# A change to a kernel

A Trainium2 kernel in Tile for eight cores. Each change is traced through the code before it is run; then its result is given, and at the end why.

## The inputs

From the reference program:

~~~python
kernel_name = 'mk_cond_resid_d1_seqx_r2_f433bc'
~~~

The reference program's inputs, by name, type and shape, before any split over the cores:

~~~text
x: bfloat16 [16, 512, 512]
cond_1024: bfloat16 [16, 512]
L0_cond_position: bfloat16 [512, 8, 2]
L0_cond_mod_w: bfloat16 [512, 1536]
L0_cond_mod_b: bfloat16 [1536]
L0_cond_w_qkv: bfloat16 [512, 1536]
L0_cond_w_out: bfloat16 [512, 512]
L0_cond_q_norm_w: bfloat16 [32]
L0_cond_k_norm_w: bfloat16 [32]
~~~

## The kernel

This version passes the check below.

~~~python
import concourse.bass as bass
import concourse.tile as tile
from concourse import mybir
from concourse.masks import make_identity
BF, F16, F32 = mybir.dt.bfloat16, mybir.dt.float16, mybir.dt.float32
ALU = mybir.AluOpType
ACTF = mybir.ActivationFunctionType
AX = mybir.AxisListType
EPS = 1e-6
MS = 1.0
MESH = ("core_a", "core_b", "hbm")
def input_shard_spec():
    return {"x": (MESH, None, None), "cond_1024": (MESH, None)}
def kernel(tc, ins, outs):
    nc = tc.nc
    x, cond = ins["x"], ins["cond_1024"]
    pos, mod_w, mod_b = ins["L0_cond_position"], ins["L0_cond_mod_w"], ins["L0_cond_mod_b"]
    w_qkv, w_out = ins["L0_cond_w_qkv"], ins["L0_cond_w_out"]
    qnw, knw = ins["L0_cond_q_norm_w"], ins["L0_cond_k_norm_w"]
    out = outs[0]
    groups = [list(range(8))]
    import contextlib
    with contextlib.ExitStack() as es:
        const = es.enter_context(tc.sbuf_pool(name="const", bufs=1))
        work = es.enter_context(tc.sbuf_pool(name="work", bufs=2))
        rp = es.enter_context(tc.sbuf_pool(name="rp", bufs=3))
        big = es.enter_context(tc.sbuf_pool(name="big", bufs=2))
        ps_g = es.enter_context(tc.psum_pool(name="ps_g", bufs=2))
        ps_s = es.enter_context(tc.psum_pool(name="ps_s", bufs=2))
        ps_t = es.enter_context(tc.psum_pool(name="ps_t", bufs=2))
        nc.scalar.preload_act_table_set("natural_log_exp_and_others")
        c_sb = const.tile([2, 512], BF, name="c_sb")
        nc.sync.dma_start(out=c_sb[:], in_=cond[:, :])
        wrow = const.tile([1, 64], BF, name="wrow")
        nc.scalar.dma_start(out=wrow[:, 0:32], in_=qnw[:].unsqueeze(0))
        nc.scalar.dma_start(out=wrow[:, 32:64], in_=knw[:].unsqueeze(0))
        x_sb = [const.tile([128, 4, 512], BF, name=f"x_sb{b}") for b in range(2)]
        nc.sync.dma_start(out=x_sb[0][:], in_=x[0].rearrange("(t p) d -> p t d", p=128))
        pos_sb = const.tile([128, 4, 8, 2], BF, name="pos_sb")
        nc.scalar.dma_start(out=pos_sb[:], in_=pos.rearrange("(t p) j c -> p t j c", p=128))
        mb_sb = const.tile([1, 1536], BF, name="mb_sb")
        nc.scalar.dma_start(out=mb_sb[:], in_=mod_b[:].unsqueeze(0))
        wq_v = w_qkv.rearrange("(k p) c -> p k c", p=128)
        mw_v = mod_w.rearrange("(k p) c -> p k c", p=128)
        wq_sb = [const.tile([128, 4, 2, 256], BF, name=f"wq_sb{h}") for h in range(2)]
        mw_ss = const.tile([128, 4, 1024], BF, name="mw_ss")
        mw_g = const.tile([128, 4, 512], BF, name="mw_g")
        wv_sb = const.tile([128, 4, 512], BF, name="wv_sb")
        wo_sb = const.tile([128, 4, 512], BF, name="wo_sb")
        for qk in range(2):
            nc.scalar.dma_start(out=wq_sb[0][:, :, qk, :], in_=wq_v[:, :, qk * 512:qk * 512 + 256])
        nc.sync.dma_start(out=mw_ss[:], in_=mw_v[:, :, 0:1024])
        nc.sync.dma_start(out=wv_sb[:], in_=wq_v[:, :, 1024:1536])
        for qk in range(2):
            nc.scalar.dma_start(out=wq_sb[1][:, :, qk, :], in_=wq_v[:, :, qk * 512 + 256:qk * 512 + 512])
        nc.sync.dma_start(out=x_sb[1][:], in_=x[1].rearrange("(t p) d -> p t d", p=128))
        nc.sync.dma_start(out=mw_g[:], in_=mw_v[:, :, 1024:1536])
        nc.sync.dma_start(out=wo_sb[:], in_=w_out.rearrange("(k p) c -> p k c", p=128))
        ident = const.tile([128, 128], F16, name="ident")
        make_identity(nc, ident[:])
        ones2 = const.tile([1, 128], BF, name="ones2")
        nc.vector.memset(ones2[:], 1.0)
        onesf = const.tile([1, 2], F16, name="onesf")
        nc.vector.memset(onesf[:], 1.0)
        eps_t = const.tile([128, 1], F32, name="eps_t")
        nc.vector.memset(eps_t[:], EPS)
        qkr = [const.tile([128, 2, 2, 64, 8], F16, name=f"qkr{t}") for t in range(4)]
        for t in range(4):
            nc.gpsimd.memset(qkr[t][:, :, :, 32:64, :].rearrange("p h i e m -> p (h i) (e m)"), 0.0)
            nc.gpsimd.memset(qkr[t][:, :, :, 32, 4:8], MS)
        vaug = [const.tile([128, 4, 16, 33], F16, name=f"vaug{b}") for b in range(2)]
        for b in range(2):
            nc.gpsimd.memset(vaug[b][:, :, :, 32:33], 1.0)
        w_ps = ps_g.tile([128, 2, 32], F32, name="g")
        nc.tensor.matmul(w_ps[:], lhsT=ones2[:], rhs=wrow[:].rearrange("o (a e) -> o a e", a=2), start=True, stop=True)
        wt = const.tile([128, 2, 32], F32, name="wt")
        nc.vector.tensor_scalar_mul(wt[:, 0, :], w_ps[:, 0, :], 32 ** -0.5)
        nc.vector.tensor_copy(wt[:, 1, :], w_ps[:, 1, :])
        ss = const.tile([128, 8, 2], F32, name="ss")
        sT = const.tile([128, 4, 2], F16, name="sT")
        def mod_path():
            cT_ps = ps_g.tile([128, 4, 2], F32, name="g")
            for k in range(4):
                nc.tensor.matmul(cT_ps[:, k, :], lhsT=c_sb[:, k * 128:(k + 1) * 128], rhs=ident[0:2, 0:2], start=True, stop=True)
            cT = const.tile([128, 8], F32, name="cT")
            nc.vector.tensor_copy(cT[:], cT_ps[:].rearrange("p k b -> p (k b)"))
            e_c = const.tile([128, 8], F32, name="e_c")
            nc.scalar.activation(out=e_c[:], in_=cT[:], func=ACTF.Exp, scale=-1.0)
            nc.vector.tensor_scalar_add(e_c[:], e_c[:], 1.0)
            nc.vector.reciprocal(e_c[:], e_c[:])
            nc.vector.tensor_mul(sT[:].rearrange("p k b -> p (k b)"), e_c[:], cT[:])
            ss_ps = ps_g.tile([128, 8, 2], F32, name="g")
            for c in range(8):
                for k in range(4):
                    nc.tensor.matmul(ss_ps[:, c, :], lhsT=mw_ss[:, k, c * 128:(c + 1) * 128], rhs=sT[:, k, :], start=(k == 0), stop=False)
                nc.tensor.matmul(ss_ps[:, c, :], lhsT=mb_sb[:, c * 128:(c + 1) * 128], rhs=onesf[:], start=False, stop=True)
            nc.vector.tensor_copy(ss[:, 0:4, :], ss_ps[:, 0:4, :])
            nc.vector.tensor_scalar_add(ss[:, 4:8, :], ss_ps[:, 4:8, :], 1.0)
        CA = const.tile([128, 4, 32, 16], F16, name="CA")
        SB = const.tile([128, 4, 16, 16], F16, name="SB")
        cas = const.tile([128, 4, 2, 32], F32, name="cas")
        sbs = const.tile([128, 4, 2, 16], F32, name="sbs")
        wn = const.tile([128, 2, 8], F32, name="wn")
        nc.vector.tensor_scalar_mul(wn[:], wt[:, :, 1:16:2], -1.0)
        for qk in range(2):
            for r in range(2):
                cosb = pos_sb[:, :, :, 0]
                sinb = pos_sb[:, :, :, 1]
                wb = wt[:, qk, r:16:2].unsqueeze(1).to_broadcast([128, 4, 8])
                nc.vector.tensor_mul(cas[:, :, qk, r:16:2], cosb, wb)
                wb2 = (wn[:, qk, :] if r == 0 else wt[:, qk, 0:16:2]).unsqueeze(1).to_broadcast([128, 4, 8])
                nc.vector.tensor_mul(sbs[:, :, qk, r:16:2], sinb, wb2)
            nc.gpsimd.tensor_copy(cas[:, :, qk, 16:32], wt[:, qk, 16:32].unsqueeze(1).to_broadcast([128, 4, 16]))
        for t in range(4):
            for qk in range(2):
                nc.gpsimd.tensor_copy(CA[:, t].rearrange("p e (i m) -> p e i m", i=2)[:, :, :, qk * 4:qk * 4 + 4],
                                      cas[:, t, qk, :].unsqueeze(2).unsqueeze(3).to_broadcast([128, 32, 2, 4]))
                nc.gpsimd.tensor_copy(SB[:, t].rearrange("p e (i m) -> p e i m", i=2)[:, :, :, qk * 4:qk * 4 + 4],
                                      sbs[:, t, qk, :].unsqueeze(2).unsqueeze(3).to_broadcast([128, 16, 2, 4]))
        V, G = nc.vector, nc.gpsimd
        wc = [const.tile([128, 4, 32, 2, 8], F16, name=f"wc{h}") for h in range(2)]
        wm = [const.tile([128, 4, 16], F32, name=f"wm{h}") for h in range(2)]
        def center_mean(h):
            for k in range(4):
                V.tensor_reduce(out=wm[h][:, k, :], in_=wq_sb[h][:, k].rearrange("p a (n e) -> p (a n) e", e=32), op=ALU.add, axis=AX.X)
                if k % 2:
                    yield
            V.tensor_scalar_mul(wm[h][:], wm[h][:], 1.0 / 32)
        def center_sub(h, k, eng):
            eng.tensor_tensor(
                out=wc[h][:, k],
                in0=wq_sb[h][:, k].rearrange("p a c -> p (a c)").rearrange("p (m i e) -> p e i m", i=2, e=32),
                in1=wm[h][:, k, :].rearrange("p (m i) -> p i m", i=2).unsqueeze(1).to_broadcast([128, 32, 2, 8]),
                op=ALU.subtract)
        def center1():
            yield from center_mean(1)
            for k in range(4):
                center_sub(1, k, G)
            yield
        hT = [const.tile([128, 4, 512], F16, name=f"hT{b}") for b in range(2)]
        LNS = {}
        def ln_stats(b):
            mv = work.tile([128, 4, 2], F32, name="mv")
            for t in range(4):
                st = work.tile([128, 6], F32, name="bst")
                V.bn_stats(out=st[:], in_=x_sb[b][:, t, :])
                V.bn_aggr(out=mv[:, t, :], in_=st[:])
                if t % 2:
                    yield
            rs = work.tile([128, 4], F32, name="rs")
            nc.scalar.activation(out=rs[:], in_=mv[:, :, 1], func=ACTF.Ln, bias=eps_t[:])
            nc.scalar.activation(out=rs[:], in_=rs[:], func=ACTF.Exp, scale=-0.5)
            LNS[b] = (mv, rs)
        def ln_xn(b, eng):
            mv, rs = LNS[b]
            xn = work.tile([128, 4, 512], F16, name="xn", bufs=1)
            for t in range(4):
                eng.tensor_scalar(out=xn[:, t, :], in0=x_sb[b][:, t, :], scalar1=mv[:, t, 0:1], scalar2=rs[:, t:t + 1], op0=ALU.subtract, op1=ALU.mult)
            LNS[b] = xn
        def ln_hT(b, act_ks):
            xn = LNS[b]
            for k in range(4):
                tp = ps_g.tile([128, 512], F16, name="g")
                for t in range(4):
                    nc.tensor.transpose(tp[:, t * 128:(t + 1) * 128], xn[:, t, k * 128:(k + 1) * 128], ident[:])
                if k in act_ks:
                    nc.scalar.activation(out=hT[b][:, k, :], in_=tp[:], func=ACTF.Identity, scale=ss[:, 4 + k, b:b + 1], bias=ss[:, k, b:b + 1])
                else:
                    V.tensor_scalar(out=hT[b][:, k, :], in0=tp[:], scalar1=ss[:, 4 + k, b:b + 1], scalar2=ss[:, k, b:b + 1], op0=ALU.mult, op1=ALU.add)
                yield
        def ln1():
            yield from ln_stats(1)
            yield
            ln_xn(1, G)
            yield
        def qk_rope(b, t, h, eng):
            ps = ps_g.tile([128, 512], F32, name="g")
            for k in range(4):
                nc.tensor.matmul(ps[:], lhsT=hT[b][:, k, t * 128:(t + 1) * 128], rhs=wc[h][:, k].rearrange("p e a n -> p (e a n)"), start=(k == 0), stop=(k == 3))
            qf = rp.tile([128, 32, 16], F16, name="qf")
            nc.scalar.copy(out=qf[:].rearrange("p e n -> p (e n)"), in_=ps[:])
            sq = rp.tile([128, 32, 16], BF, name="sq")
            nc.scalar.activation(out=sq[:].rearrange("p e n -> p (e n)"), in_=ps[:], func=ACTF.Square)
            t1 = rp.tile([128, 32, 16], F16, name="t1")
            t2 = rp.tile([128, 8, 2, 16], F16, name="t2")
            sbv = SB[:, t].rearrange("p (j r) n -> p j r n", r=2)
            qv = qf[:, 0:16, :].rearrange("p (j r) n -> p j r n", r=2)
            def rot():
                eng.tensor_mul(t1[:], qf[:], CA[:, t])
                for r in range(2):
                    eng.tensor_mul(t2[:, :, r, :], qv[:, :, 1 - r, :], sbv[:, :, r, :])
                eng.tensor_add(t1[:, 0:16, :], t1[:, 0:16, :], t2[:].rearrange("p j r n -> p (j r) n"))
            if eng is G:
                rot()
            yield
            n = 16
            cur = sq
            while n >= 1:
                nxt = rp.tile([128, n, 16], BF if n > 4 else F32, name=f"sq{n}")
                V.tensor_add(nxt[:], cur[:, 0:n, :], cur[:, n:2 * n, :])
                cur = nxt
                n //= 2
            yield
            rstd = rp.tile([128, 16], F16, name="rstd")
            lnv = rp.tile([128, 16], F32, name="lnv")
            nc.scalar.activation(out=lnv[:], in_=cur[:, 0, :], func=ACTF.Ln, bias=eps_t[:], scale=1.0 / 32)
            nc.scalar.activation(out=rstd[:], in_=lnv[:], func=ACTF.Exp, scale=-0.5)
            if eng is V:
                rot()
            yield
            eng.tensor_mul(qkr[t][:, h, :, 0:32, :], t1[:].rearrange("p e (i m) -> p i e m", i=2),
                           rstd[:].rearrange("p (i m) -> p i m", i=2).unsqueeze(2).to_broadcast([128, 2, 32, 8]))
            yield
        QK = {}
        def qk_T(b, h):
            for pp in range(2):
                for qk in range(2):
                    tl = big.tile([128, 2, 512], F16, name=f"T{h}{qk}{pp}")
                    tp = ps_g.tile([128, 2, 512], F16, name="g")
                    for i in range(2):
                        m = qk * 4 + pp * 2 + i
                        for t in range(4):
                            nc.tensor.transpose(
                                tp[:, i, t * 128:(t + 1) * 128],
                                qkr[t][:, h].rearrange("p i e m -> p (i e) m")[:, :, m],
                                ident[:])
                    V.tensor_copy(tl[:], tp[:])
                    for i in range(2):
                        QK[b, qk, h * 4 + pp * 2 + i] = (tl, i)
                    yield
        def v_proj(b):
            for t in range(4):
                ps = ps_g.tile([128, 512], F32, name="g")
                for k in range(4):
                    nc.tensor.matmul(ps[:], lhsT=hT[b][:, k, t * 128:(t + 1) * 128], rhs=wv_sb[:, k, :], start=(k == 0), stop=(k == 3))
                nc.scalar.copy(out=vaug[b][:, t, :, 0:32], in_=ps[:].rearrange("p (h e) -> p h e", e=32))
                yield
        wob = [const.tile([128, 4, 512], F16, name=f"wob{b}") for b in range(2)]
        def gate(b):
            srep = work.tile([128, 4, 128], F16, name="srep", bufs=1)
            G.tensor_copy(srep[:], sT[:, :, b:b + 1].to_broadcast([128, 4, 128]))
            yield
            ps = ps_g.tile([128, 512], F32, name="g")
            for k in range(4):
                nc.tensor.matmul(ps[:], lhsT=srep[:, k, :], rhs=mw_g[:, k, :], start=(k == 0), stop=False)
            nc.tensor.matmul(ps[:], lhsT=ones2[:], rhs=mb_sb[:, 1024:1536], start=False, stop=True)
            g = work.tile([128, 512], F32, name="gate", bufs=1)
            nc.scalar.copy(out=g[:], in_=ps[:])
            for k in range(4):
                G.tensor_mul(wob[b][:, k, :], wo_sb[:, k, :], g[:])
            yield
        osb = [const.tile([128, 4, 512], F16, name=f"osb{b}") for b in range(2)]
        def score_max(b, pr, qts):
            qT, qi = QK[b, 0, pr]
            kT, ki = QK[b, 1, pr]
            nq = len(qts)
            q0, W = qts[0] * 128, len(qts) * 128
            nm = rp.tile([128, 2, nq], F16, name=f"nm{nq}")
            for j, qt in enumerate(qts):
                s = ps_s.tile([128, 2, 512], F32, name="s")
                for i in range(2):
                    r = slice(64 * i, 64 * i + 64)
                    nc.tensor.matmul(s[:, i, :], lhsT=qT[r, qi, qt * 128:(qt + 1) * 128], rhs=kT[r, ki, :], start=True, stop=True)
                V.tensor_reduce(out=nm[:, :, j], in_=s[:], op=ALU.max, axis=AX.X, negate=True)
                if j < nq - 1:
                    yield
            yield
            mp = ps_g.tile([2 * nq, 128], F16, name="g")
            nc.tensor.transpose(mp[:], nm[:].rearrange("p i j -> p (i j)"), ident[:])
            mr = rp.tile([2 * nq, 128], F16, name=f"mr{nq}")
            nc.scalar.copy(out=mr[:], in_=mp[:])
            for i in range(2):
                nc.sync.dma_start(out=qT[64 * i + 32:64 * i + 33, qi, q0:q0 + W].rearrange("o (j p) -> o j p", p=128), in_=mr[i * nq:(i + 1) * nq, :])
            yield
        def probs_v(b, pr, qts):
            qT, qi = QK[b, 0, pr]
            kT, ki = QK[b, 1, pr]
            nq = len(qts)
            q0, W = qts[0] * 128, len(qts) * 128
            g = 512 // W
            PT = work.tile([128, 4, 2, 512], F16, name="PT")
            for k0 in range(0, 4, g):
                for i in range(2):
                    r = slice(64 * i, 64 * i + 64)
                    st = ps_t.tile([128, g, W], F32, name="st")
                    for u in range(g):
                        nc.tensor.matmul(st[:, u, :], lhsT=kT[r, ki, (k0 + u) * 128:(k0 + u + 1) * 128], rhs=qT[r, qi, q0:q0 + W], start=True, stop=True)
                    nc.scalar.activation(out=PT[:, k0:k0 + g, i, 0:W], in_=st[:], func=ACTF.Exp)
                if k0 + g < 4:
                    yield
            yield
            o = ps_g.tile([128, nq, 2, 33], F32, name="g")
            for j in range(nq):
                for i in range(2):
                    for kt in range(4):
                        nc.tensor.matmul(o[:, j, i, :], lhsT=PT[:, kt, i, j * 128:(j + 1) * 128], rhs=vaug[b][:, kt, pr * 2 + i, :], start=(kt == 0), stop=(kt == 3))
            rr = rp.tile([128, nq, 2], F32, name=f"rr{nq}")
            V.reciprocal(rr[:], o[:, :, :, 32])
            V.tensor_tensor(
                out=osb[b][:, qts[0]:qts[0] + nq, pr * 64:pr * 64 + 64].rearrange("p t (i e) -> p t i e", i=2),
                in0=o[:, :, :, 0:32], in1=rr[:].unsqueeze(3).to_broadcast([128, nq, 2, 32]), op=ALU.mult)
            yield
        def finish(b, qts):
            nq = len(qts)
            y = work.tile([128, nq, 512], BF, name=f"y{nq}", bufs=1)
            for j, t in enumerate(qts):
                tp = ps_g.tile([128, 4, 128], F16, name="g")
                for k in range(4):
                    nc.tensor.transpose(tp[:, k, :], osb[b][:, t, k * 128:(k + 1) * 128], ident[:])
                oT = work.tile([128, 4, 128], F16, name="oT")
                V.tensor_copy(oT[:], tp[:])
                yield
                ps = ps_g.tile([128, 512], F32, name="g")
                for k in range(4):
                    nc.tensor.matmul(ps[:], lhsT=oT[:, k, :], rhs=wob[b][:, k, :], start=(k == 0), stop=(k == 3))
                V.tensor_tensor(out=y[:, j, :], in0=ps[:], in1=x_sb[b][:, t, :], op=ALU.add)
                yield
            ev = big.tile([128, 8, nq, 512], BF, name="ev", bufs=1)
            with tc.collective(replica_groups=groups, shared_outs=[ev[:]], sems=1) as cc:
                (recv,) = cc.sems
                inc = cc.remote_dma_broadcast_einops(ev[:], y[:], remote_sem=recv, repeat="R p t f -> S p R t f")
                cc.wait_inc(recv, inc, acquire=[ev[:]])
            q0 = qts[0] * 128
            for j in range(nq):
                nc.sync.dma_start(
                    out=out[:, q0 + j * 128:q0 + (j + 1) * 128, :].rearrange("(r b) p d -> p b r d", b=2)[:, b],
                    in_=ev[:, :, j, :])
        ALL = [0, 1, 2, 3]
        def run(*gens):
            gens = list(gens)
            while gens:
                for g in list(gens):
                    if next(g, "end") == "end":
                        gens.remove(g)
        def chain(*gens):
            for g in gens:
                yield from g
        def stagger(*gens):
            live = []
            gens = list(gens)
            while gens or live:
                if gens:
                    live.append(gens.pop(0))
                for g in list(live):
                    if next(g, "end") == "end":
                        live.remove(g)
                yield
        ET = mybir.EngineType
        with tc.manual_schedule(engines={ET.PE, ET.Activation, ET.DVE}):
            run(ln_stats(0))
            mod_path()
            run(center_mean(0))
            ln_xn(0, V)
            run(ln_hT(0, (1, 3)))
            for k in range(4):
                center_sub(0, k, G if k == 3 else V)
            run(stagger(*[qk_rope(0, t, 0, V) for t in range(4)]))
            run(qk_T(0, 0))
            run(score_max(0, 0, ALL), v_proj(0))
            units = [(0, pr, ALL) for pr in range(8)] + [(1, pr, [0, 1, 2]) for pr in range(8)] + [(1, pr, [3]) for pr in range(8)]
            fill = {
                0: lambda: [chain(center1(), qk_rope(0, 0, 1, V))],
                1: lambda: [stagger(qk_rope(0, 1, 1, V), qk_rope(0, 2, 1, G))],
                2: lambda: [chain(qk_rope(0, 3, 1, V), qk_T(0, 1))],
                3: lambda: [chain(ln1(), ln_hT(1, (0, 1, 2, 3)))],
                4: lambda: [stagger(qk_rope(1, 0, 0, G), qk_rope(1, 1, 0, V))],
                5: lambda: [stagger(qk_rope(1, 2, 0, G), qk_rope(1, 3, 0, V)), gate(0)],
                6: lambda: [qk_T(1, 0)],
                7: lambda: [v_proj(1), qk_rope(1, 0, 1, G)],
                8: lambda: [stagger(qk_rope(1, 1, 1, V)), finish(0, [0, 1])],
                9: lambda: [stagger(qk_rope(1, 2, 1, G), qk_rope(1, 3, 1, V))],
                10: lambda: [qk_T(1, 1), finish(0, [2, 3])],
                11: lambda: [gate(1)],
                16: lambda: [chain(finish(1, [0, 1]), finish(1, [2]))],
            }
            for n in range(len(units)):
                gs = []
                if n + 1 < len(units):
                    gs.append(score_max(*units[n + 1]))
                gs.append(probs_v(*units[n]))
                gs += fill.get(n, lambda: [])()
                run(*gs)
            run(finish(1, [3]))
~~~

## The check

Each version is built for the chip and then run in the instruction-level simulator with its race detector on. The run must end, and the outputs must be finite and agree with the reference within bounds. A version can fail by a data race, a semaphore race, a deadlock, NaN or inf, wrong values, a read of memory that it has not written, or a refusal by the build. The simulator fills memory that was never written with NaN and refuses most reads of bytes that still belong to an earlier tile. Tile gives a tile its slot at its first write; tiles of one tag take their slots in the order in which the code first writes them, while other ready work may be reordered; a deadlock over slots is found when the kernel is built.

## Change 1, to the kernel above

~~~diff
--- before.py
+++ after.py
@@ -89,6 +89,7 @@
             nc.vector.tensor_scalar_add(e_c[:], e_c[:], 1.0)
             nc.vector.reciprocal(e_c[:], e_c[:])
             nc.vector.tensor_mul(sT[:].rearrange("p k b -> p (k b)"), e_c[:], cT[:])
+        def mod_ss():
             ss_ps = ps_g.tile([128, 8, 2], F32, name="g")
             for c in range(8):
                 for k in range(4):
@@ -101,30 +102,30 @@
         cas = const.tile([128, 4, 2, 32], F32, name="cas")
         sbs = const.tile([128, 4, 2, 16], F32, name="sbs")
         wn = const.tile([128, 2, 8], F32, name="wn")
-        nc.vector.tensor_scalar_mul(wn[:], wt[:, :, 1:16:2], -1.0)
-        for qk in range(2):
-            for r in range(2):
-                cosb = pos_sb[:, :, :, 0]
-                sinb = pos_sb[:, :, :, 1]
-                wb = wt[:, qk, r:16:2].unsqueeze(1).to_broadcast([128, 4, 8])
-                nc.vector.tensor_mul(cas[:, :, qk, r:16:2], cosb, wb)
-                wb2 = (wn[:, qk, :] if r == 0 else wt[:, qk, 0:16:2]).unsqueeze(1).to_broadcast([128, 4, 8])
-                nc.vector.tensor_mul(sbs[:, :, qk, r:16:2], sinb, wb2)
-            nc.gpsimd.tensor_copy(cas[:, :, qk, 16:32], wt[:, qk, 16:32].unsqueeze(1).to_broadcast([128, 4, 16]))
-        for t in range(4):
+        def tables():
+            nc.vector.tensor_scalar_mul(wn[:], wt[:, :, 1:16:2], -1.0)
             for qk in range(2):
-                nc.gpsimd.tensor_copy(CA[:, t].rearrange("p e (i m) -> p e i m", i=2)[:, :, :, qk * 4:qk * 4 + 4],
-                                      cas[:, t, qk, :].unsqueeze(2).unsqueeze(3).to_broadcast([128, 32, 2, 4]))
-                nc.gpsimd.tensor_copy(SB[:, t].rearrange("p e (i m) -> p e i m", i=2)[:, :, :, qk * 4:qk * 4 + 4],
-                                      sbs[:, t, qk, :].unsqueeze(2).unsqueeze(3).to_broadcast([128, 16, 2, 4]))
+                for r in range(2):
+                    cosb = pos_sb[:, :, :, 0]
+                    sinb = pos_sb[:, :, :, 1]
+                    wb = wt[:, qk, r:16:2].unsqueeze(1).to_broadcast([128, 4, 8])
+                    nc.vector.tensor_mul(cas[:, :, qk, r:16:2], cosb, wb)
+                    wb2 = (wn[:, qk, :] if r == 0 else wt[:, qk, 0:16:2]).unsqueeze(1).to_broadcast([128, 4, 8])
+                    nc.vector.tensor_mul(sbs[:, :, qk, r:16:2], sinb, wb2)
+                nc.gpsimd.tensor_copy(cas[:, :, qk, 16:32], wt[:, qk, 16:32].unsqueeze(1).to_broadcast([128, 4, 16]))
+            for t in range(4):
+                for qk in range(2):
+                    nc.gpsimd.tensor_copy(CA[:, t].rearrange("p e (i m) -> p e i m", i=2)[:, :, :, qk * 4:qk * 4 + 4],
+                                          cas[:, t, qk, :].unsqueeze(2).unsqueeze(3).to_broadcast([128, 32, 2, 4]))
+                    nc.gpsimd.tensor_copy(SB[:, t].rearrange("p e (i m) -> p e i m", i=2)[:, :, :, qk * 4:qk * 4 + 4],
+                                          sbs[:, t, qk, :].unsqueeze(2).unsqueeze(3).to_broadcast([128, 16, 2, 4]))
         V, G = nc.vector, nc.gpsimd
         wc = [const.tile([128, 4, 32, 2, 8], F16, name=f"wc{h}") for h in range(2)]
         wm = [const.tile([128, 4, 16], F32, name=f"wm{h}") for h in range(2)]
         def center_mean(h):
-            for k in range(4):
-                V.tensor_reduce(out=wm[h][:, k, :], in_=wq_sb[h][:, k].rearrange("p a (n e) -> p (a n) e", e=32), op=ALU.add, axis=AX.X)
-                if k % 2:
-                    yield
+            for qk in range(2):
+                V.tensor_reduce(out=wm[h][:, :, qk * 8:qk * 8 + 8], in_=wq_sb[h][:, :, qk, :].rearrange("p k (n e) -> p k n e", e=32), op=ALU.add, axis=AX.X)
+                yield
             V.tensor_scalar_mul(wm[h][:], wm[h][:], 1.0 / 32)
         def center_sub(h, k, eng):
             eng.tensor_tensor(
@@ -173,7 +174,7 @@
             yield
             ln_xn(1, G)
             yield
-        def qk_rope(b, t, h, eng):
+        def qk_rope(b, t, h, eng, gap=2):
             ps = ps_g.tile([128, 512], F32, name="g")
             for k in range(4):
                 nc.tensor.matmul(ps[:], lhsT=hT[b][:, k, t * 128:(t + 1) * 128], rhs=wc[h][:, k].rearrange("p e a n -> p (e a n)"), start=(k == 0), stop=(k == 3))
@@ -189,24 +190,20 @@
                 eng.tensor_mul(t1[:], qf[:], CA[:, t])
                 for r in range(2):
                     eng.tensor_mul(t2[:, :, r, :], qv[:, :, 1 - r, :], sbv[:, :, r, :])
+            def rot2():
                 eng.tensor_add(t1[:, 0:16, :], t1[:, 0:16, :], t2[:].rearrange("p j r n -> p (j r) n"))
-            if eng is G:
-                rot()
-            yield
-            n = 16
-            cur = sq
-            while n >= 1:
-                nxt = rp.tile([128, n, 16], BF if n > 4 else F32, name=f"sq{n}")
-                V.tensor_add(nxt[:], cur[:, 0:n, :], cur[:, n:2 * n, :])
-                cur = nxt
-                n //= 2
-            yield
+            for _ in range(gap):
+                yield
+            rot()
+            var = rp.tile([128, 16], F32, name="var")
+            V.tensor_reduce(out=var[:], in_=sq[:].rearrange("p e n -> p n e"), op=ALU.add, axis=AX.X)
+            rot2()
+            for _ in range(gap):
+                yield
             rstd = rp.tile([128, 16], F16, name="rstd")
             lnv = rp.tile([128, 16], F32, name="lnv")
-            nc.scalar.activation(out=lnv[:], in_=cur[:, 0, :], func=ACTF.Ln, bias=eps_t[:], scale=1.0 / 32)
+            nc.scalar.activation(out=lnv[:], in_=var[:], func=ACTF.Ln, bias=eps_t[:], scale=1.0 / 32)
             nc.scalar.activation(out=rstd[:], in_=lnv[:], func=ACTF.Exp, scale=-0.5)
-            if eng is V:
-                rot()
             yield
             eng.tensor_mul(qkr[t][:, h, :, 0:32, :], t1[:].rearrange("p e (i m) -> p i e m", i=2),
                            rstd[:].rearrange("p (i m) -> p i m", i=2).unsqueeze(2).to_broadcast([128, 2, 32, 8]))
@@ -250,56 +247,53 @@
                 G.tensor_mul(wob[b][:, k, :], wo_sb[:, k, :], g[:])
             yield
         osb = [const.tile([128, 4, 512], F16, name=f"osb{b}") for b in range(2)]
-        def score_max(b, pr, qts):
-            qT, qi = QK[b, 0, pr]
-            kT, ki = QK[b, 1, pr]
-            nq = len(qts)
-            q0, W = qts[0] * 128, len(qts) * 128
-            nm = rp.tile([128, 2, nq], F16, name=f"nm{nq}")
-            for j, qt in enumerate(qts):
+        class Unit:
+            def __init__(self, b, pr, qts):
+                self.b, self.pr, self.qts = b, pr, qts
+                self.nq = len(qts)
+                self.q0, self.W = qts[0] * 128, len(qts) * 128
+                self.g = 512 // self.W
+            def S(self, j):
+                if j == 0:
+                    (self.qT, self.qi), (self.kT, self.ki) = QK[self.b, 0, self.pr], QK[self.b, 1, self.pr]
+                    self.nm = rp.tile([128, 2, self.nq], F16, name=f"nm{self.nq}")
+                qt = self.qts[j]
                 s = ps_s.tile([128, 2, 512], F32, name="s")
                 for i in range(2):
                     r = slice(64 * i, 64 * i + 64)
-                    nc.tensor.matmul(s[:, i, :], lhsT=qT[r, qi, qt * 128:(qt + 1) * 128], rhs=kT[r, ki, :], start=True, stop=True)
-                V.tensor_reduce(out=nm[:, :, j], in_=s[:], op=ALU.max, axis=AX.X, negate=True)
-                if j < nq - 1:
-                    yield
-            yield
-            mp = ps_g.tile([2 * nq, 128], F16, name="g")
-            nc.tensor.transpose(mp[:], nm[:].rearrange("p i j -> p (i j)"), ident[:])
-            mr = rp.tile([2 * nq, 128], F16, name=f"mr{nq}")
-            nc.scalar.copy(out=mr[:], in_=mp[:])
-            for i in range(2):
-                nc.sync.dma_start(out=qT[64 * i + 32:64 * i + 33, qi, q0:q0 + W].rearrange("o (j p) -> o j p", p=128), in_=mr[i * nq:(i + 1) * nq, :])
-            yield
-        def probs_v(b, pr, qts):
-            qT, qi = QK[b, 0, pr]
-            kT, ki = QK[b, 1, pr]
-            nq = len(qts)
-            q0, W = qts[0] * 128, len(qts) * 128
-            g = 512 // W
-            PT = work.tile([128, 4, 2, 512], F16, name="PT")
-            for k0 in range(0, 4, g):
+                    nc.tensor.matmul(s[:, i, :], lhsT=self.qT[r, self.qi, qt * 128:(qt + 1) * 128], rhs=self.kT[r, self.ki, :], start=True, stop=True)
+                V.tensor_reduce(out=self.nm[:, :, j], in_=s[:], op=ALU.max, axis=AX.X, negate=True)
+            def M(self):
+                nq = self.nq
+                mp = ps_g.tile([2 * nq, 128], F16, name="g")
+                nc.tensor.transpose(mp[:], self.nm[:].rearrange("p i j -> p (i j)"), ident[:])
+                mr = rp.tile([2 * nq, 128], F16, name=f"mr{nq}")
+                nc.scalar.copy(out=mr[:], in_=mp[:])
+                for i in range(2):
+                    nc.sync.dma_start(out=self.qT[64 * i + 32:64 * i + 33, self.qi, self.q0:self.q0 + self.W].rearrange("o (j p) -> o j p", p=128), in_=mr[i * nq:(i + 1) * nq, :])
+            def E(self, n):
+                g, W, q0 = self.g, self.W, self.q0
+                if n == 0:
+                    self.PT = work.tile([128, 4, 2, 512], F16, name="PT")
+                k0 = n * g
                 for i in range(2):
                     r = slice(64 * i, 64 * i + 64)
                     st = ps_t.tile([128, g, W], F32, name="st")
                     for u in range(g):
-                        nc.tensor.matmul(st[:, u, :], lhsT=kT[r, ki, (k0 + u) * 128:(k0 + u + 1) * 128], rhs=qT[r, qi, q0:q0 + W], start=True, stop=True)
-                    nc.scalar.activation(out=PT[:, k0:k0 + g, i, 0:W], in_=st[:], func=ACTF.Exp)
-                if k0 + g < 4:
-                    yield
-            yield
-            o = ps_g.tile([128, nq, 2, 33], F32, name="g")
-            for j in range(nq):
-                for i in range(2):
-                    for kt in range(4):
-                        nc.tensor.matmul(o[:, j, i, :], lhsT=PT[:, kt, i, j * 128:(j + 1) * 128], rhs=vaug[b][:, kt, pr * 2 + i, :], start=(kt == 0), stop=(kt == 3))
-            rr = rp.tile([128, nq, 2], F32, name=f"rr{nq}")
-            V.reciprocal(rr[:], o[:, :, :, 32])
-            V.tensor_tensor(
-                out=osb[b][:, qts[0]:qts[0] + nq, pr * 64:pr * 64 + 64].rearrange("p t (i e) -> p t i e", i=2),
-                in0=o[:, :, :, 0:32], in1=rr[:].unsqueeze(3).to_broadcast([128, nq, 2, 32]), op=ALU.mult)
-            yield
+                        nc.tensor.matmul(st[:, u, :], lhsT=self.kT[r, self.ki, (k0 + u) * 128:(k0 + u + 1) * 128], rhs=self.qT[r, self.qi, q0:q0 + W], start=True, stop=True)
+                    nc.scalar.activation(out=self.PT[:, k0:k0 + g, i, 0:W], in_=st[:], func=ACTF.Exp)
+            def PV(self):
+                nq = self.nq
+                o = ps_g.tile([128, nq, 2, 33], F32, name="g")
+                for j in range(nq):
+                    for i in range(2):
+                        for kt in range(4):
+                            nc.tensor.matmul(o[:, j, i, :], lhsT=self.PT[:, kt, i, j * 128:(j + 1) * 128], rhs=vaug[self.b][:, kt, self.pr * 2 + i, :], start=(kt == 0), stop=(kt == 3))
+                rr = rp.tile([128, nq, 2], F32, name=f"rr{nq}")
+                V.reciprocal(rr[:], o[:, :, :, 32])
+                V.tensor_tensor(
+                    out=osb[self.b][:, self.qts[0]:self.qts[0] + nq, self.pr * 64:self.pr * 64 + 64].rearrange("p t (i e) -> p t i e", i=2),
+                    in0=o[:, :, :, 0:32], in1=rr[:].unsqueeze(3).to_broadcast([128, nq, 2, 32]), op=ALU.mult)
         def finish(b, qts):
             nq = len(qts)
             y = work.tile([128, nq, 512], BF, name=f"y{nq}", bufs=1)
@@ -345,39 +339,71 @@
                     if next(g, "end") == "end":
                         live.remove(g)
                 yield
+        def every(k, *gens):
+            live, gens, n = [], list(gens), 0
+            while gens or live:
+                if gens and n % k == 0:
+                    live.append(gens.pop(0))
+                n += 1
+                for g in list(live):
+                    if next(g, "end") == "end":
+                        live.remove(g)
+                yield
+        def delay(n, gen):
+            for _ in range(n):
+                yield
+            yield from gen
+        units = [Unit(0, pr, ALL) for pr in range(8)]
+        for qts in ([0, 1], [2], [3]):
+            units += [Unit(1, pr, qts) for pr in range(8)]
+        fills = {
+            0: lambda: chain(every(2, *[qk_rope(0, t, 1, G) for t in range(4)]), qk_T(0, 1)),
+            6: lambda: chain(ln1(), delay(2, ln_hT(1, (0, 1, 2, 3))), gate(0)),
+            12: lambda: chain(every(3, *[qk_rope(1, t, 0, G) for t in range(4)]), qk_T(1, 0)),
+            22: lambda: chain(every(2, *[qk_rope(1, t, 1, V if t == 3 else G) for t in range(4)]), qk_T(1, 1)),
+            34: lambda: v_proj(1),
+            42: lambda: chain(finish(0, [0, 1]), gate(1), finish(0, [2, 3])),
+        }
         ET = mybir.EngineType
         with tc.manual_schedule(engines={ET.PE, ET.Activation, ET.DVE}):
+            mod_path()
             run(ln_stats(0))
-            mod_path()
-            run(center_mean(0))
+            tables()
             ln_xn(0, V)
-            run(ln_hT(0, (1, 3)))
+            mod_ss()
+            run(center_mean(0), ln_hT(0, (1, 3)))
             for k in range(4):
                 center_sub(0, k, G if k == 3 else V)
-            run(stagger(*[qk_rope(0, t, 0, V) for t in range(4)]))
-            run(qk_T(0, 0))
-            run(score_max(0, 0, ALL), v_proj(0))
-            units = [(0, pr, ALL) for pr in range(8)] + [(1, pr, [0, 1, 2]) for pr in range(8)] + [(1, pr, [3]) for pr in range(8)]
-            fill = {
-                0: lambda: [chain(center1(), qk_rope(0, 0, 1, V))],
-                1: lambda: [stagger(qk_rope(0, 1, 1, V), qk_rope(0, 2, 1, G))],
-                2: lambda: [chain(qk_rope(0, 3, 1, V), qk_T(0, 1))],
-                3: lambda: [chain(ln1(), ln_hT(1, (0, 1, 2, 3)))],
-                4: lambda: [stagger(qk_rope(1, 0, 0, G), qk_rope(1, 1, 0, V))],
-                5: lambda: [stagger(qk_rope(1, 2, 0, G), qk_rope(1, 3, 0, V)), gate(0)],
-                6: lambda: [qk_T(1, 0)],
-                7: lambda: [v_proj(1), qk_rope(1, 0, 1, G)],
-                8: lambda: [stagger(qk_rope(1, 1, 1, V)), finish(0, [0, 1])],
-                9: lambda: [stagger(qk_rope(1, 2, 1, G), qk_rope(1, 3, 1, V))],
-                10: lambda: [qk_T(1, 1), finish(0, [2, 3])],
-                11: lambda: [gate(1)],
-                16: lambda: [chain(finish(1, [0, 1]), finish(1, [2]))],
-            }
-            for n in range(len(units)):
-                gs = []
-                if n + 1 < len(units):
-                    gs.append(score_max(*units[n + 1]))
-                gs.append(probs_v(*units[n]))
-                gs += fill.get(n, lambda: [])()
-                run(*gs)
-            run(finish(1, [3]))
+            run(every(1, *[qk_rope(0, t, 0, G if t == 1 else V, gap=1) for t in range(4)]), delay(2, center1()))
+            qt0 = qk_T(0, 0)
+            next(qt0)
+            next(qt0)
+            run(delay(1, qt0), v_proj(0))
+            idx = 0
+            sched = {}
+            for u, un in enumerate(units):
+                for j in range(un.nq):
+                    sched.setdefault(idx, [[], [], [], []])[3].append(lambda un=un, j=j: un.S(j))
+                    idx += 1
+                last = idx - 1
+                nE = 4 // un.g
+                sched.setdefault(last + 2, [[], [], [], []])[0].append(lambda un=un: un.M())
+                for n in range(nE):
+                    sched.setdefault(last + 4 + n * un.nq // nE, [[], [], [], []])[2].append(lambda un=un, n=n: un.E(n))
+                pvi = last + 4 + un.nq + 1
+                sched.setdefault(pvi, [[], [], [], []])[1].append(lambda un=un, u=u: (un.PV(), done.append(u)))
+            done = []
+            live = []
+            fin = {15: [0, 1], 23: [2], 31: [3]}
+            for i in range(max(sched) + 1):
+                if i in fills:
+                    live.append(fills[i]())
+                for grp in [sched.get(i, [[], [], [], []])[q] for q in (0, 3, 1, 2)]:
+                    for f in grp:
+                        f()
+                for u in [u for u in fin if u in done]:
+                    live.append(finish(1, fin.pop(u)))
+                for g in list(live):
+                    if next(g, "end") == "end":
+                        live.remove(g)
+            run(*live)
~~~

### Trace

1. Hunks in order.
 - `mod_path` is split. `mod_ss` takes `ss_ps` and the writes of `ss`.
 - The table code (`wn`, `cas`, `sbs`, `CA`, `SB`) moves into `tables()`.
 - `center_mean` reduces per `qk` over `[128,4,8,32]`.
 - `qk_rope` gains `gap`. The halving tree (`sq16` and smaller) becomes one `var` reduce, and `rot` is split into `rot` and `rot2`.
 - `score_max` and `probs_v` become class `Unit` with `S`, `M`, `E`, `PV` (tags `nm`, `s`, `mr`, `PT`, `st`, `rr`, and `g` in PSUM).
 - `every`, `delay`, `units`, `fills`, the prologue order, `sched` and `fin` are new.

2. Prologue: is each moved read behind its write?
 - `mod_path()` writes `sT`; `mod_ss()` reads it later and writes `ss`.
 - `run(center_mean(0), ln_hT(0, ...))` follows `mod_ss`, so `ss` exists.
 - `LNS[0]` holds `xn` after `ln_xn(0, V)`. `wn` and `cas` are filled in `tables()` before the first rope.
 - `center1` runs to its end in the same `run` as the first ropes, so `wc[1]` is ready for fill 0.
 - The prologue closes.

3. `center_mean` shapes: out `wm[h][:, :, qk*8:qk*8+8]` is [128,4,8]; in is [128,4,8,32], reduced over the last axis. Indices qk*8+n match the old `(a n)` order. `var` is [128,16] from `p n e`, a bf16 input to an fp32 output on VectorE, all in SBUF. Both are legal.

4. Slots of the rope tags (`rp`, three buffers). With gap 2, `t1` is first written at step 2 and last read at step 5. Under `every(2)`, the starts are 0, 2, 4, 6. The fourth `t1` is written at step 8, after the first was read at step 5. With gap 1 under `every(1)`, the fourth `t1` is written at 4 and the first is read at 3. No slot is stuck.

5. Fill 0 against units 4 to 7 (h = 1). `qk_rope` with gap 2 yields six times and ends on its seventh `next`. Under `every(2)` the last rope starts at i = 6 and ends at i = 12. `qk_T(0,1)` then makes its four groups at i = 13, 14, 15, 16. Unit 4's `S(0)` is at i = 16 and needs `QK[0,0,4]` (13) and `QK[0,1,4]` (14). Unit 6 starts at 24. This one holds.

6. Fill 6: when is each part of `hT[1]` written? `ln_stats(1)` yields after t = 1 and t = 3.
 - i = 6: t 0 and 1. i = 7: t 2 and 3.
 - i = 8: `rs`, then the `yield` in `ln1`.
 - i = 9: `ln_xn(1, G)` and its yield.
 - i = 10 and 11: the two yields of `delay(2, ...)`.
 - i = 12: `ln_hT` with k = 0. i = 13: k = 1. i = 14: k = 2. i = 15: k = 3.
 - i = 16 and 17: `gate(0)`.

7. Fill 12: when is `hT[1]` first read? At i = 12 the loop executes `live.append(fills[i]())`, then goes over `live`. Fill 6 was appended earlier and takes its turn first, so it emits only the k = 0 write. The new chain then enters `every(3, ...)` with `n % k == 0`, starts `qk_rope(1, 0, 0, G)` at once and runs it to its first yield. `gap` delays only what comes after the matmuls and the two ScalarE reads of `ps`.

8. Those matmuls are `for k in range(4): nc.tensor.matmul(ps[:], lhsT=hT[b][:, k, t*128:(t+1)*128], ...)`. With b = 1 and t = 0 they read `hT[1][:, 0..3, 0:128]`. Only k = 0 has a writer earlier in the code; the writers of k = 1, 2, 3 are emitted at i = 13, 14, 15. Could another line write those bytes? `hT[1]` is a `const` tile, written only in `ln_hT(1, ...)`, and that is called once. Could dependency tracking hold the matmul back? It orders a read after writes already traced. A write traced later becomes a write that must follow the read. PE order is also manual, so nothing delays this matmul past i = 15.

9. In the earlier version, `chain(ln1(), ln_hT(1, ...))` at unit 3 ran out inside `run` before unit 4 started its ropes. That ordering came from the fill's end, and the new `live` list does not wait for it. The next rope (t = 1) starts at i = 15, after k = 3 in the same trip, so only t = 0 is hit: three blocks of 128 columns, never written.

10. Remaining reads.
 - `qk_T(1,0)`: the last rope starts at 21 and ends at 27, so the groups fall at 28 to 31; unit 8's `S(0)` is at 32.
 - `qk_T(1,1)`: groups at 35 to 38; unit 12 starts at 40.
 - `v_proj(1)`: 34 to 37; unit 8's `PV` is at 33+4+2+1 = 40.
 - `finish(0, ...)` starts at 42, after unit 7's `PV` at 40.

11. `PT` has two slots. Unit 7 holds one from 35 to its `PV` at 40, unit 8 one from 37 to 40, and unit 9's first `E` is at 39. Is that a cycle? The ScalarE Exp of unit 9 waits for `PV` of unit 7. On PE, between the two, stand unit 9's four `st` matmuls (two slots, freed by Exps of i = 38) and `S` of unit 12, which VectorE drains. No `M` falls at 40, and `o` needs a `g` slot that no stalled copy holds. PE reaches `PV`, so this is a stall only.
 At units 15 to 17, `E` of unit 17 at 53 waits for `PV` of unit 15 at 54. `M` of unit 20 takes one `g` slot there, and `o` can take the other. No cycle appears.

12. Weighing. The read of `hT[1]` at i = 12 is certain on every schedule, because its writers come later in the code. The simulator holds NaN in those bytes, so the first event is a read of memory not written; NaN in `ps` and in the scores of batch 1 would be its consequence. No data race, space fault or deadlock was found ahead of it. The forecast is a failure by the unwritten read, with NaN as the alternative name for the same fault.

Verdict before the run: it reads memory that it has not written, or goes out of bounds (chance of passing: 4 in 100).

### Result

The version read memory that it had not written, or went out of bounds.

~~~text
concourse.bass_interp.WorkerFailure: Worker process crashed during simulation: 1 (exit code 1), 2 (exit code 1), 3 (exit code 1), 4 (exit code 1), 5 (exit code 1), 6 (exit code 1), 7 (exit code 1), 8 (exit code 1)
Worker 1 raised RuntimeError: Attempt to read data for sbuf tensor hT1_187 (id: 41) accessed memory that's uninitialized
(The other workers' errors are in this exception's `raised`, and on stderr.)
~~~

## Trying a fix

Steps 6 to 8 already found this fault. The message names `hT1_187`, which is `hT[1]`: the rope of fill 12 reads k = 0 to 3 at i = 12, while fill 6 writes k = 1, 2, 3 at i = 13, 14, 15. Starting that producer at 2 ends it at 11.

~~~diff
--- before.py
+++ after.py
@@ -359,5 +359,5 @@
         fills = {
             0: lambda: chain(every(2, *[qk_rope(0, t, 1, G) for t in range(4)]), qk_T(0, 1)),
-            6: lambda: chain(ln1(), delay(2, ln_hT(1, (0, 1, 2, 3))), gate(0)),
+            2: lambda: chain(ln1(), delay(2, ln_hT(1, (0, 1, 2, 3))), gate(0)),
             12: lambda: chain(every(3, *[qk_rope(1, t, 0, G) for t in range(4)]), qk_T(1, 0)),
             22: lambda: chain(every(2, *[qk_rope(1, t, 1, V if t == 3 else G) for t in range(4)]), qk_T(1, 1)),
~~~

The four blocks are written at i = 8 to 11, before fill 12 reads them at 12, and the deadlines of `qk_T(1, 0)` stay. The new overlap is with fill 0's ropes: both use tag `g`, but each `g` tile is drained in its own step, and `xn` is free since the prologue. The `PT` waits at i = 39 and 53 are untouched and find no cycle. A hidden second fault remains the main risk. Chance of passing: 84 in 100.

The patched version passed the check.

The pass confirms that all four blocks now precede their reader. The patch cures the fault, and the rope's matmuls now wait for the four writes that they need; it was not run on a chip. It gives up the later start: `ln1` and `ln_hT(1, ...)` now fall among fill 0's ropes, and `gate(0)` moves from i = 16 and 17 to 12 and 13. The recounted hand-offs leave no second place to mend, but the table still enforces none: the last block, at 11, is one trip ahead of 12.

## Why change 1 failed

Dependencies are traced in code order, so a read can wait only for a write that stands earlier in the code; a later one must follow the read. That comes from the code and the stated check on unwritten memory. Before the change, `run` emptied unit 3's fill before unit 4's began. A chip would be harmed too: the matmuls would consume leftover SBUF bytes and batch 1 would come out wrong (not run).

The trace in hindsight. Steps 6 to 8 decided it: the trip count for `ln_hT(1, ...)` set against the first read at i = 12. Step 9 also holds: the rope for t = 1 starts at i = 15, behind the k = 3 write of that trip.

The `PT` stalls in step 11 recount the same way (unit 9's first `E` at 39 against unit 7's `PV` at 40; unit 17's `E` at 53 against unit 15's `PV` at 54). Those lines stand unchanged in the patched version, which built and ran, so no deadlock lies there. The NaN in step 12 was not seen, since the refused read stopped the simulation first.

To carry over. When generators that used to run to completion before the next stage become fills stepped one yield per trip, count the trip of each producer's last write and compare it with the consumer's first read, which may fall before the consumer's first yield.
